# A change to a kernel

A Trainium2 kernel in raw Bass. Each change is traced through the code before it is run; then its result is given, and at the end why.

## The inputs

From the reference program:

~~~python
kernel_name = 'mk_decoder_preln_d1_seqx_r8_9339b6'
~~~

The reference program's inputs, by name, type and shape:

~~~text
x: float32 [16, 256, 128]
ctx_768: float32 [16, 1601, 96]
L0_attn_w_q: float32 [128, 128]
L0_attn_b_q: float32 [128]
L0_attn_w_k: float32 [128, 128]
L0_attn_b_k: float32 [128]
L0_attn_w_v: float32 [128, 128]
L0_attn_b_v: float32 [128]
L0_attn_w_out: float32 [128, 128]
L0_attn_b_out: float32 [128]
L0_xattn_Wq: float32 [128, 1024]
L0_xattn_Wk: float32 [96, 1024]
L0_xattn_Wv: float32 [96, 1024]
L0_xattn_Wo: float32 [1024, 128]
L0_xattn_bo: float32 [128]
L0_ffn_attention_mask: float32 [4, 1, 512, 512]
L0_ffn_position_ids: int32 [4, 512]
L0_ffn_router_w: float32 [128, 1]
L0_ffn_router_b: float32 [1]
L0_ffn_wq: float32 [128, 128]
L0_ffn_wk: float32 [128, 128]
L0_ffn_wv: float32 [128, 128]
L0_ffn_wo: float32 [128, 128]
L0_ffn_w1: float32 [128, 512]
L0_ffn_w2: float32 [512, 128]
L0_ffn_ln1: float32 [128]
L0_ffn_ln2: float32 [128]
~~~

## The kernel

This version passes the check below. Parts that the changes do not touch are left out, as marked.

~~~python
from contextlib import ExitStack
import numpy as np
import concourse.bass as bass
from concourse import mybir
F32 = mybir.dt.float32
BF16 = mybir.dt.bfloat16
I32 = mybir.dt.int32
ALU = mybir.AluOpType
ACT = mybir.ActivationFunctionType
AX_X = mybir.AxisListType.X
P = 128
B, S, D = 16, 256, 128
T = S // P
NC, DC = 1601, 96
H, DH = 16, 64
KT = 13
KP = -(-NC // KT)
KFULL = NC - (KP - 1) * KT
HP = H // 2
W2 = 2 * S
TILES = HP * KT
# ... lines 22 to 27 left out
LN_EPS, RMS_EPS = 1e-5, 1e-6
ROPE_BASE = 10000.0
PRING = 8
AV_LAG = 4
# ... lines 32 to 34 left out
class Engine:
    def __init__(self, eng, sem):
        self.eng, self.sem, self.n, self.seen = eng, sem, 0, {}
    def did(self, ins):
        self.n += 1
        ins.then_inc(self.sem, 1)
        return Mark(self.sem, self.n)
    def wait(self, *marks):
        for m in marks:
            if m is not None and self.seen.get(id(m.sem), 0) < m.value:
                self.eng.wait_ge(m.sem, m.value)
                self.seen[id(m.sem)] = m.value
# ... lines 47 to 53 left out
def build(nc, a, out):
    with ExitStack() as ctx:
        regions = [ctx.enter_context(ExitStack())]
        def sb(name, shape, dt=F32):
            return regions[-1].enter_context(nc.sbuf_tensor(name, shape, dt))
        def sem(name):
            return ctx.enter_context(nc.semaphore(name))
        PE = Engine(nc.tensor, sem("pe_steps"))
        AC = Engine(nc.scalar, sem("act_steps"))
        VE = Engine(nc.vector, sem("dve_steps"))
        PO = Engine(nc.gpsimd, sem("pool_steps"))
# ... lines 65 to 67 left out
        def load(key, dst, src, eng=sp):
            if key not in arrival:
                arrival[key] = Arrival(sem("in_" + key))
            return arrival[key].of(eng.dma_start(dst, src))
        PS = ctx.enter_context(nc.psum_tensor("PS", [P, 8, 512], F32))
        ident = sb("ident", [P, P])
# ... lines 74 to 81 left out
        wqT = sb("wqT", [P, P])
        wkT = sb("wkT", [P, P])
        wv = sb("wv", [P, P])
        woutT = sb("woutT", [P, P])
        wvo = sb("wvo", [P, P])
        cols = sb("cols", [P, 3])
        brow = sb("brow", [P, P])
        xbo = sb("xbo", [P, P])
        crow = sb("crow", [P, P])
        big = {n: (n, [P, HP, D if n in ("xWqT", "xWo") else DC]) for n in ("xWqT", "xWkT", "xWvT", "xWo")}
# ... lines 92 to 96 left out
        ln1r = sb("ln1r", [P, P])
        ln2r = sb("ln2r", [P, P])
        rwr = sb("rwr", [P, P])
        rbc = sb("rbc", [P, 1])
        posi = sb("posi", [P, MB, T], I32)
        msk = sb("msk", [P, MB, T, S])
        X = sb("X", [P, B * T, D])
        X3 = sb("X3", [P, B * T, D + 2])
# ... lines 105 to 115 stand in the diff
                    w_in = load("w", cols[:, i:i + 1], a[n].rearrange("(p o) -> p o", o=1), act)
                for n, t in (("b_out", brow), ("xbo", xbo), ("ln1", ln1r), ("ln2", ln2r)):
# ... lines 118 to 135 stand in the diff
        Cl = [sb(f"Cl{i}", [KP, KT, DC], BF16) for i in range(2)]
        ChT = [sb(f"ChT{i}", [DC + 2, KT, KP], BF16) for i in range(2)]
# ... lines 138 to 163 stand in the diff
            sp_wait = (c_split.get(b - 1),)
            SP.wait(*sp_wait)
            load("ctx", Cf[0:KP - 1, :, :], c[b, 0:last, :].rearrange("(p t) d -> p t d", t=KT))
            load("ctx", Cf[KP - 1:KP, 0:KFULL, :],
                 c[b, last:NC, :].rearrange("(o t) d -> o t d", o=1))
            return load("ctx", Cf[KP - 1:KP, KFULL:KT, :],
                        c[b, NC - (KT - KFULL):NC, :].rearrange("(o t) d -> o t d", o=1))
        c_split = {}
        ctx_in = {0: load_context(0)}
        for n, t in (("wq", fwq[:, 0, :]), ("wk", fwq[:, 1, :]), ("wv", fwv[:, :]), ("wo", fwo[:, :]),
                     ("w1", fw1[:, :]), ("w2", fw2[:, :, :])):
            src = a["f" + n]
            fw_in = load("fw", t, src.rearrange("(j p) n -> p j n", p=P) if n == "w2" else src)
        fw_in = load("fw", posi[:, :, :], a["position_ids"][:, 0:S].rearrange("b (p t) -> p b t", t=T))
        for mb in range(MB):
            fw_in = load("fw", msk[:, mb, :, :],
                         a["attention_mask"][mb, 0, 0:S, 0:S].rearrange("(p t) n -> p t n", t=T))
        def const(ins):
            m = PO.did(ins)
            PO.wait(m)
            return m
        const(pool.memset(ident[:, :], 0.0))
        const(pool.memset(identb[:, :], 0.0))
        const(pool.memset(lower[:, :, :, :], 1.0))
        m0 = const(pool.memset(headmask[:, :], 1.0))
        m0 = const(pool.memset(blockmask[:, :], 1.0))
        PO.wait(m0)
        for t in (ident, identb):
            ident_ready = const(pool.affine_select(out=t[:, :], in_=t[:, :], compare_op=ALU.not_equal, fill=1.0,
                                                    base=0, pattern=[[-1, P]], channel_multiplier=1))
        consts = const(pool.memset(minus_half[:, :], -0.5))
        for i in range(FD // 2):
            inv = float(np.float32(1.0) / np.power(np.float32(ROPE_BASE), np.float32(2 * i / FD)))
            const(pool.memset(inv_freq[:, i:i + 1], inv))
        for t in range(T):
            const(pool.affine_select(out=lower[:, t, :, :], in_=lower[:, t, :, :], compare_op=ALU.is_gt, fill=0.0,
                                      base=t, pattern=[[-1, T], [-T, P]], channel_multiplier=T))
        m1 = const(pool.affine_select(out=headmask[:, :], in_=headmask[:, :], compare_op=ALU.is_ge, fill=0.0,
                                       base=0, pattern=[[-FD, FH]], channel_multiplier=1))
        m2 = const(pool.affine_select(out=blockmask[:, :].rearrange("p (h d) -> p h d", d=FD),
# ... lines 204 to 206 left out
        PO.wait(m1, m2)
        const(pool.affine_select(out=headmask[:, :], in_=headmask[:, :], compare_op=ALU.is_ge, fill=0.0,
                                  base=FD - 1, pattern=[[FD, FH]], channel_multiplier=-1))
        const(pool.affine_select(out=blockmask[:, :].rearrange("p (h d) -> p h d", d=FD),
                                  in_=blockmask[:, :].rearrange("p (h d) -> p h d", d=FD),
                                  compare_op=ALU.is_ge, fill=0.0,
                                  base=31, pattern=[[32, 4], [0, FD]], channel_multiplier=-1))
        m3 = const(pool.iota(sloti[:, :], pattern=[[1, CAP]], base=0, channel_multiplier=0))
        PO.wait(m3)
        m4 = const(pool.tensor_copy(slots[:, :], sloti[:, :]))
        PO.wait(m4)
        const(pool.memset(slots[:, NSEL:CAP], -1.0))
# ... lines 219 to 227 stand in the diff
            PO.wait(m)
            return PO.did(pool.tensor_tensor(dst, dst, minus_half[:, 0:n], ALU.pow))
        PE.wait(w_in, ident_ready)
        pe.matmul(PS[:, 0, 0:P], wv[:, :], woutT[:, :], start=True, stop=True)
        made = PE.did(pe.matmul(PS[:, 1, 0:P], cols[:, 2:3].to_broadcast([P, P]), woutT[:, :], start=True, stop=True))
        VE.wait(made, w_in)
# ... lines 234 to 241 stand in the diff
                r = slice(DH * even, DH * even + DH)
                for j in range(4):
                    c = j * P
                    pe.matmul(PS[:, banks[even], c:c + DC], big["xWqT"][r, 4 * q + j, :], big["xWkT"][r, 4 * q + j, :],
                              start=True, stop=True)
# ... lines 247 to 389 stand in the diff
        PH = PF[:, :, :].bitcast(BF16).rearrange("p r (n w) -> p r n w", w=2)[:, :, :, 1]
# ... lines 391 to 402 stand in the diff
        x_marks = {}
        def split_context(b):
            i = b % 2
            PO.wait(ctx_in[b], av_used.get(b - 2), c_tr.get(b - 2))
            m = PO.did(pool.tensor_copy(Ch[i][:, :, 0:DC], Cf[:, :, :]))
            PO.wait(m)
            c_split[b] = PO.did(pool.tensor_tensor(Cl[i][:, :, :], Cf[:, :, :], Ch[i][:, :, 0:DC], ALU.subtract))
        c_tr, c_ready = {}, {}
        def transpose_context(b, part, t0, t1):
            i = b % 2
            src, dst = (Ch, ChT) if part == 0 else (Cl, ClT)
            bank = PS[0:DC, 7, :].bitcast(BF16)
            PE.wait(c_split[b], small_free[0], ident_ready)
            for t in range(t0, t1):
                m = pe.transpose(bank[:, (t - t0) * KP:(t - t0 + 1) * KP], src[i][:, t, 0:DC], identb[0:KP, 0:KP])
            c_tr[b] = PE.did(m)
            AC.wait(c_tr[b], st_used.get(b - 2), consts)
            m = AC.did(act.activation(dst[i][0:DC, t0:t1, :],
                                      bank[:, 0:(t1 - t0) * KP].rearrange("p (t k) -> p t k", k=KP), ACT.Copy))
            small_free[0] = c_ready[b] = m
# ... lines 423 to 431 stand in the diff
            hi = AC.did(act.activation(AH[i][0:DC, cols_], PS[0:DC, 7, :], ACT.Copy))
            VE.wait(hi)
            m = VE.did(dve.tensor_tensor(AL[i][:, cols_], PS[0:DC, 7, :], AH[i][0:DC, cols_], ALU.subtract))
# ... lines 435 to 441 stand in the diff
                m = pe.matmul(PS[:, MAXB[k] + n, 0:NKEY], AH[i][0:DC, ht * P:(ht + 1) * P], keys[:, c:c + NKEY],
                              start=True, stop=True)
            m = PE.did(m)
            max_used[b] = m
# ... lines 446 to 473 stand in the diff
            m = PE.did(pe.matmul(o, ClT[i][:, t, :], AH[i][0:DC, cols_], start=False, stop=True))
            st_used[b] = m
            AC.wait(m, av_done.get(n - PRING))
            exp_done[n] = st_free[k] = AC.did(act.activation(PF[:, r, :], o, ACT.Exp))
            if n % 2:
                VE.wait(exp_done[n], av_done.get(n - PRING))
                lo_done[n] = lo_done[n - 1] = VE.did(dve.tensor_tensor(
                    PL[:, r - 1:r + 1, :], PF[:, r - 1:r + 1, :], PH[:, r - 1:r + 1, :], ALU.subtract))
        def values_tile(n):
            b, hp, t = n // TILES, n % TILES // KT, n % KT
            i, r = b % 2, n % PRING
            rows = KP if t < KFULL else KP - 1
            PE.wait(exp_done[n], c_split[b])
            if t == 0:
                PE.wait(acc_free[0])
            c_hi, c_lo = Ch[i][0:rows, t, :], Cl[i][0:rows, t, :]
            pe.matmul(PS[0:DC + 1, 6, :], c_hi, PH[0:rows, r, :], start=(t == 0), stop=False)
            pe.matmul(PS[0:DC, 6, :], c_lo, PH[0:rows, r, :], start=False, stop=False)
            PE.wait(lo_done[n])
            m = PE.did(pe.matmul(PS[0:DC + 1, 6, :], c_hi, PL[0:rows, r, :], start=False, stop=(t == KT - 1)))
            av_done[n] = av_used[b] = m
# ... lines 495 to 523 stand in the diff
                                                    scale=1.0, scalar=0.0, op0=ALU.mult, op1=ALU.add,
# ... lines 525 to 536 stand in the diff
            VE.wait(sel_steps["row"], consts)
            for t in range(T):
                w = X3[:, T * b + t, D:D + 1]
                for j, op in enumerate((ALU.is_gt, ALU.is_ge)):
                    VE.did(dve.tensor_scalar(junk[:, 2 * t + j, :], row, w, None, op, ALU.add,
                                             accum_out=cnt[:, i, j, t:t + 1]))
                m = VE.did(dve.scalar_tensor_tensor(out=junk[:, 4 + t, :], in0=row, scalar=w,
                                                    in1=lower[:, t, :, :].rearrange("p u q -> p (u q)"),
                                                    op0=ALU.is_equal, op1=ALU.mult, accum_out=cnt[:, i, 2, t:t + 1]))
            small_free[0] = m
            VE.wait(m)
            VE.did(dve.tensor_tensor(rank[:, i, :], cnt[:, i, 0, :], cnt[:, i, 2, :], ALU.add))
            m = VE.did(dve.tensor_scalar(keep[:, i, :], cnt[:, i, 1, :], NSEL + 0.5, None, ALU.is_gt))
            VE.wait(m)
            for t in range(T):
                VE.did(dve.tensor_scalar(GT[:, T * b + t, :], slots[:, :], rank[:, i, t:t + 1], None, ALU.is_equal))
                m = VE.did(dve.scalar_tensor_tensor(out=X[:, T * b + t, :], in0=X3[:, T * b + t, 0:D],
# ... lines 554 to 577 stand in the diff
                split_context(b + 1)
# ... lines 579 to 605 stand in the diff
        for gq in range(NG):
            for b4 in range(4):
                for t in range(T):
                    tt = (4 * gq + b4) * T + t
                    r = slice(32 * b4, 32 * b4 + 32)
                    pe.matmul(PS[r, gq, 0:D + 2], GT[:, tt, :], X3[:, tt, :], start=(t == 0), stop=(t == T - 1))
                for t in range(T):
                    tt = (4 * gq + b4) * T + t
                    r = slice(32 * b4, 32 * b4 + 32)
                    m = pe.matmul(PS[r, 4 + gq, 0:S], GT[:, tt, :], msk[:, min(4 * gq + b4, MB - 1), t, :],
# ... lines 616 to 618 left out
            xs_ready = VE.did(dve.tensor_copy(XS[:, gq, :], PS[:, gq, 0:D + 2]))
            AC.wait(gathered)
            if gq == 0:
                mrow = sb("mrow", [P, NG, S])
            mrow_ready = AC.did(act.activation(mrow[:, gq, :], PS[:, 4 + gq, 0:S], ACT.Copy))
        ss = sb("ss", [P, 2, NG])
        hn = sb("hn", [P, NG, D])
        sq = sb("sq", [P, NG, D])
        def rmsnorm_rows(x_of, gain, which, after):
            VE.wait(after)
            for k in range(NG):
                m = VE.did(dve.tensor_tensor_reduce(out=sq[:, k, :], in0=x_of(k), in1=x_of(k), scale=1.0, scalar=0.0,
                                                    op0=ALU.mult, op1=ALU.add, accum_out=ss[:, which, k:k + 1]))
            r = rsqrt(ss[:, which, :], ss[:, which, :], NG, 1.0 / D, RMS_EPS, m)
            VE.wait(r)
            for k in range(NG):
                m = VE.did(dve.scalar_tensor_tensor(out=hn[:, k, :], in0=x_of(k), scalar=ss[:, which, k:k + 1],
                                                    in1=gain[:, :], op0=ALU.mult, op1=ALU.mult))
            return m
        def transpose_rows(dst, src_of, bank, after):
            PE.wait(*after)
            for k in range(NG):
                m = pe.transpose(PS[:, bank, k * P:(k + 1) * P], src_of(k), ident[:, :])
            m = PE.did(m)
            AC.wait(m)
# ... lines 644 to 653 left out
        VE.wait(xs_ready, consts)
# ... lines 655 to 661 left out
        for part in TURN:
# ... lines 663 to 674 left out
        AC.wait(m)
# ... lines 676 to 703 left out
        AC.wait(m)
# ... lines 705 to 709 left out
        AC.wait(hnT_ready)
# ... lines 711 to 729 left out
        PO.wait(qk_ready, trig_ready)
# ... lines 731 to 757 left out
        for gq in range(NG):
            for b4 in range(4):
                b = 4 * gq + b4
                VE.wait(fkT_ready, kx_used.get(b - 4))
# ... lines 762 to 780 left out
            AC.wait(m)
# ... lines 782 to 790 left out
        for gq in range(NG):
# ... lines 792 to 795 left out
            AC.wait(m)
# ... lines 797 to 824 left out
        PO.wait(sel_steps[B - 1])
# ... lines 826 to 840 left out
        for f in range(F // P):
            m = PE.did(pe.matmul(PS[:, tbank[f], :], fw1[:, f * P:(f + 1) * P], hn2T[:, :], start=True, stop=True))
            AC.wait(m)
# ... lines 844 to 858 left out
        for g2 in range(2):
# ... lines 860 to 873 left out
            last = stored.of(sp.dma_start(out_dram[:, 8 * g2:8 * g2 + 8, :, :], X4[:, 8 * g2:8 * g2 + 8, :, :]))
        SP.wait(last)
# ... lines 876 to 902 left out
~~~

## The check

Each version is built for the chip and then run in the instruction-level simulator with its race detector on. The run must end, and the outputs must be finite and agree with the reference within bounds. A version can fail by a data race, a semaphore race, a deadlock, NaN or inf, wrong values, a read of memory that it has not written, or a refusal by the build. The simulator fills memory that was never written with NaN and refuses most reads of bytes that still belong to an earlier tile.

## Change 1, to the kernel above

~~~diff
--- before.py
+++ after.py
@@ -105,11 +105,10 @@
         GT = sb("GT", [P, B * T, CAP])
         x_dram = a["x"].rearrange("b (p t) d -> p b t d", t=T)
         X4 = X[:, :, :].rearrange("p (b t) d -> p b t d", t=T)
-        NPAIR = B // 2
         x_in = []
-        for pr in range(NPAIR):
-            x_in.append(load(f"x{pr}", X4[:, 2 * pr:2 * pr + 2, :, :], x_dram[:, 2 * pr:2 * pr + 2, :, :]))
-            if pr == 0:
+        for b in range(B):
+            x_in.append(load(f"x{b}", X4[:, b, :, :], x_dram[:, b, :, :]))
+            if b == 0:
                 for n, t in (("w_qT", wqT), ("w_kT", wkT), ("w_v", wv), ("w_outT", woutT)):
                     w_in = load("w", t[:, :], a[n], act)
                 for i, n in enumerate(("b_q", "b_k", "b_v")):
@@ -118,18 +117,18 @@
                     w_in = load("w", t[:, :], a[n].rearrange("(o n) -> o n", o=1).to_broadcast([P, P]), act)
                 w_in = load("w", rwr[:, :], a["router_w"].rearrange("n o -> o n").to_broadcast([P, P]), act)
                 w_in = load("w", rbc[:, :], a["router_b"].rearrange("(o n) -> o n", o=1).to_broadcast([P, 1]), act)
-        stats = sb("stats", [P, 4, 6])
-        mv = sb("mv", [P, 2, 4, 2])
-        rstd = sb("rstd", [P, 2, 4])
+        stats = sb("stats", [P, 3, T, 6])
+        mv = sb("mv", [P, 3, T, 2])
+        rstd = sb("rstd", [P, 3, T])
         junk = sb("junk", [P, 8, S], BF16)
         cnt = sb("cnt", [P, 2, 3, T])
         wraw = sb("wraw", [P, 2, T])
         keep = sb("keep", [P, 2, T])
         rank = sb("rank", [P, 2, T])
         regions.append(ctx.enter_context(ExitStack()))
-        X2T = sb("X2T", [P, B, S])
-        G = sb("G", [P, H, DC])
-        M = sb("M", [DC + 1, H, D + 1])
+        X2T = sb("X2T", [P, 2, B, S], BF16)
+        G = sb("G", [P, 2, H, DC], BF16)
+        M = sb("M", [DC + 1, 2, H, D + 1], BF16)
         rxa = sb("rxa", [P, 2, T])
         Cf = sb("Cf", [KP, KT, DC])
         Ch = [sb(f"Ch{i}", [KP, KT, DC + 1], BF16) for i in range(2)]
@@ -138,26 +137,26 @@
         ClT = [sb(f"ClT{i}", [DC, KT, KP], BF16) for i in range(2)]
         AH = [sb(f"AH{i}", [DC + 2, H * S], BF16) for i in range(2)]
         AL = [sb(f"AL{i}", [DC, H * S], BF16) for i in range(2)]
-        U = [sb(f"U{i}", [DC + 1, W2]) for i in range(2)]
+        U = [sb(f"U{i}", [DC + 1, 2, W2], BF16) for i in range(2)]
         pmax = sb("pmax", [P, 2, H * T, 2])
         nmax = sb("nmax", [P, 2, H * T])
         mh = sb("mh", [H * T, P], BF16)
         ml = sb("ml", [H * T, P], BF16)
+        xn = sb("xn", [P, T, D])
+        xT = sb("xT", [P, S])
+        qT = sb("qT", [P, S])
+        kT = sb("kT", [P, S])
+        vp = sb("vp", [P, T, D])
+        nm = sb("nm", [P, T])
+        den = sb("den", [P, T])
+        rden = sb("rden", [P, T])
+        ex = sb("ex", [P, T, S])
+        exT = sb("exT", [P, T, T, P])
+        xn2 = sb("xn2", [P, T, D])
         regions.append(ctx.enter_context(ExitStack()))
         big = {n: sb(*v) for n, v in big.items()}
         for n in big:
             big_in = load("xw", big[n][:, :, :], a[n].rearrange("(j p) n -> p j n", p=P), act)
-        xn = sb("xn", [P, 2, 4, D])
-        xT = sb("xT", [P, 2, W2])
-        qT = sb("qT", [P, 2, W2])
-        kT = sb("kT", [P, 2, W2])
-        vp = sb("vp", [P, 2, 4, D])
-        nm = sb("nm", [P, 2, 4])
-        den = sb("den", [P, 2, 4])
-        rden = sb("rden", [P, 2, 4])
-        ex = sb("ex", [P, 2, T, S])
-        exT = sb("exT", [P, 2, T, T, P])
-        xn2 = sb("xn2", [P, 2, 4, D])
         def load_context(b):
             c = a["ctx_768"]
             last = (KP - 1) * KT
@@ -219,9 +218,8 @@
         for i in range(2):
             const(pool.memset(ChT[i][DC:DC + 2, :, :], 1.0))
             const(pool.memset(Ch[i][:, :, DC:DC + 1], 1.0))
-        m5 = const(pool.memset(M[:, :, :], 0.0))
-        PO.wait(m5)
-        consts = const(pool.memset(M[DC:DC + 1, :, D:D + 1], 1.0))
+        const(pool.memset(M[:, :, :, :], 0.0))
+        consts = const(pool.memset(M[DC:DC + 1, 0, :, D:D + 1], 1.0))
         def rsqrt(dst, var, n, scale, eps, after):
             PO.wait(after)
             m = PO.did(pool.tensor_scalar(dst, var, scale, eps, ALU.mult, ALU.add))
@@ -234,8 +232,8 @@
         VE.did(dve.tensor_copy(wvo[:, :], PS[:, 0, 0:P]))
         wvo_ready = VE.did(dve.tensor_tensor(crow[:, :], PS[:, 1, 0:P], brow[:, :], ALU.add))
         PE.wait(big_in, wvo_ready)
-        G2 = G[:, :, :].rearrange("p (j e) c -> p e j c", e=2)
-        M2 = M[:, :, :].rearrange("p (j e) c -> p e j c", e=2)
+        G2 = G[:, :, :, :].rearrange("p w (j e) c -> p w e j c", e=2)
+        M2 = M[:, :, :, :].rearrange("p w (j e) c -> p w e j c", e=2)
         for q in range(2):
             banks = ((2, 3, 4, 5), (6, 7, 0, 1))[q]
             for even in range(2):
@@ -247,143 +245,126 @@
                     mm = pe.matmul(PS[0:DC, banks[2 + even], c:c + D], big["xWvT"][r, 4 * q + j, :],
                                    big["xWo"][r, 4 * q + j, :], start=True, stop=True)
             made = PE.did(mm)
-            AC.wait(made)
+            AC.wait(made, consts)
             VE.wait(made, consts)
             for even in range(2):
                 g4 = PS[:, banks[even], :].rearrange("p (h c) -> p h c", c=P)[:, :, 0:DC]
                 m4_ = PS[0:DC, banks[2 + even], :].rearrange("p (h c) -> p h c", c=P)
-                g_done = AC.did(act.activation(G2[:, even, 4 * q:4 * q + 4, :], g4, ACT.Copy, scale=DH ** -0.5))
-                m_done = VE.did(dve.tensor_copy(M2[0:DC, even, 4 * q:4 * q + 4, 0:D], m4_))
-        weights_done = (g_done, m_done)
-        ln_turn = [0]
+                js = slice(4 * q, 4 * q + 4)
+                g_hi = AC.did(act.activation(G2[:, 0, even, js, :], g4, ACT.Copy, scale=DH ** -0.5))
+                m_hi = AC.did(act.activation(M2[0:DC, 0, even, js, 0:D], m4_, ACT.Copy))
+                VE.wait(g_hi, m_hi)
+                VE.did(dve.scalar_tensor_tensor(out=G2[:, 1, even, js, :], in0=g4, scalar=DH ** -0.5,
+                                                in1=G2[:, 0, even, js, :], op0=ALU.mult, op1=ALU.subtract))
+                weights_done = VE.did(dve.tensor_tensor(M2[0:DC, 1, even, js, 0:D], m4_,
+                                                        M2[0:DC, 0, even, js, 0:D], ALU.subtract))
         ln_last = {}
-        def layernorm(x_of, dst_of, n, after):
-            i = ln_turn[0] % 2
-            ln_turn[0] += 1
-            VE.wait(*after)
-            VE.wait(ln_last.get("stats"), ln_last.get(i))
-            for k in range(n):
-                m = VE.did(dve.bn_stats(stats[:, k, :], x_of(k)))
-            VE.wait(m)
-            for k in range(n):
-                m = VE.did(dve.bn_aggr(mv[:, i, k, :], stats[:, k, :]))
-            ln_last["stats"] = m
-            r = rsqrt(rstd[:, i, 0:n], mv[:, i, 0:n, 1], n, 1.0, LN_EPS, m)
-            VE.wait(r)
-            for k in range(n):
-                m = VE.did(dve.tensor_scalar(dst_of(k), x_of(k), mv[:, i, k, 0:1], rstd[:, i, k:k + 1],
-                                             ALU.subtract, ALU.mult))
-            ln_last[i] = m
+        def norm_stats(which, b, x_mark):
+            VE.wait(x_mark, ln_last.get(which))
+            for t in range(T):
+                m = VE.did(dve.bn_stats(stats[:, which, t, :], X[:, T * b + t, :]))
+            VE.wait(m)
+            for t in range(T):
+                m = VE.did(dve.bn_aggr(mv[:, which, t, :], stats[:, which, t, :]))
+            ln_last["rstd", which] = rsqrt(rstd[:, which, :], mv[:, which, :, 1], T, 1.0, LN_EPS, m)
+        def norm_apply(which, b, dst_of, dst_free=None):
+            VE.wait(ln_last["rstd", which], dst_free)
+            for t in range(T):
+                m = VE.did(dve.tensor_scalar(dst_of(t), X[:, T * b + t, :], mv[:, which, t, 0:1],
+                                             rstd[:, which, t:t + 1], ALU.subtract, ALU.mult))
+            ln_last[which] = m
             return m
-        st = [dict() for _ in range(NPAIR + 6)]
+        small_free = [weights_done]
         SA_SCALE = float(D) ** -0.5
-        def g(p, k):
-            return st[p].get(k) if p >= 0 else None
-        def sa_norm(p):
-            i = p % 2
-            st[p]["xn"] = layernorm(lambda k: X[:, 4 * p + k, :], lambda k: xn[:, i, k, :], 4,
-                                    (x_in[p], g(p - 2, "xT_made")))
-        def sa_project(p):
-            i = p % 2
-            PE.wait(st[p]["xn"], ident_ready, *weights_done, g(p - 1, "xT"), g(p - 1, "x2T_ev"))
-            for k in range(4):
-                m = pe.transpose(PS[:, 0, k * P:(k + 1) * P], xn[:, i, k, :], ident[:, :])
-            st[p]["xT_made"] = PE.did(m)
-            AC.wait(st[p]["xT_made"], g(p - 2, "v_made"))
-            st[p]["xT"] = AC.did(act.activation(xT[:, i, :], PS[:, 0, :], ACT.Copy))
-            PE.wait(st[p]["xT"], w_in, wvo_ready,
-                    g(p - 1, "q"), g(p - 1, "k"), g(p - 1, "v"))
-            q_made = PE.did(pe.matmul(PS[:, 1, :], wqT[:, :], xT[:, i, :], start=True, stop=True))
-            k_made = PE.did(pe.matmul(PS[:, 2, :], wkT[:, :], xT[:, i, :], start=True, stop=True))
-            for k in range(4):
-                m = pe.matmul(PS[:, 3, k * P:(k + 1) * P], xT[:, i, k * P:(k + 1) * P], wvo[:, :], start=True, stop=True)
-            st[p]["v_made"] = PE.did(m)
-            AC.wait(q_made, g(p - 2, "s_made"))
-            st[p]["q"] = AC.did(act.activation(qT[:, i, :], PS[:, 1, :], ACT.Identity, bias=cols[:, 0:1]))
-            VE.wait(k_made, g(p - 2, "s_made"))
-            st[p]["k"] = VE.did(dve.tensor_scalar(kT[:, i, :], PS[:, 2, :], cols[:, 1:2], None, ALU.add))
-            VE.wait(st[p]["v_made"], g(p - 2, "o_made"))
-            st[p]["v"] = VE.did(dve.tensor_copy(vp[:, i, :, :], PS[:, 3, :].rearrange("p (k d) -> p k d", d=D)))
-        def sa_scores(p):
-            i = p % 2
-            PE.wait(st[p]["q"], st[p]["k"])
-            for j in range(2):
-                PE.wait(g(p - 1, f"ex{j}"))
+        sa = {}
+        bo_added, x2T_ready = {}, {}
+        def sa_transpose(b):
+            PE.wait(sa["xn"], ident_ready, small_free[0])
+            for t in range(T):
+                m = pe.transpose(PS[:, 7, t * P:(t + 1) * P], xn[:, t, :], ident[:, :])
+            sa["xn_read"] = PE.did(m)
+            AC.wait(sa["xn_read"], sa.get("xT_read"))
+            small_free[0] = sa["xT"] = AC.did(act.activation(xT[:, :], PS[:, 7, 0:S], ACT.Copy))
+        def sa_query_key(b):
+            PE.wait(sa["xT"], w_in, small_free[0])
+            pe.matmul(PS[:, 7, 0:S], wqT[:, :], xT[:, :], start=True, stop=True)
+            m = PE.did(pe.matmul(PS[:, 7, S:2 * S], wkT[:, :], xT[:, :], start=True, stop=True))
+            VE.wait(m, sa.get("scores"))
+            q = VE.did(dve.tensor_scalar(qT[:, :], PS[:, 7, 0:S], cols[:, 0:1], SA_SCALE, ALU.add, ALU.mult))
+            AC.wait(m, q, sa.get("scores"))
+            small_free[0] = sa["qk"] = AC.did(act.activation(kT[:, :], PS[:, 7, S:2 * S], ACT.Identity,
+                                                             bias=cols[:, 1:2]))
+        def sa_value(b):
+            PE.wait(wvo_ready, small_free[0])
+            for t in range(T):
+                m = pe.matmul(PS[:, 7, t * P:(t + 1) * P], xT[:, t * P:(t + 1) * P], wvo[:, :], start=True, stop=True)
+            sa["xT_read"] = PE.did(m)
+            AC.wait(sa["xT_read"], sa.get("out"))
+            small_free[0] = sa["v"] = AC.did(act.activation(vp[:, :, :], PS[:, 7, 0:T * D].rearrange(
+                "p (t d) -> p t d", d=D), ACT.Copy))
+        def sa_scores(b):
+            PE.wait(sa["qk"], small_free[0])
+            for t in range(T):
+                m = pe.matmul(PS[:, 7, t * S:(t + 1) * S], qT[:, t * P:(t + 1) * P], kT[:, :], start=True, stop=True)
+            sa["scores"] = PE.did(m)
+            VE.wait(sa["scores"], sa.get("ex"))
+            m = VE.did(dve.tensor_reduce(nm[:, :], PS[:, 7, :].rearrange("p (t n) -> p t n", n=S), AX_X, ALU.max,
+                                         negate=True))
+            AC.wait(m, sa.get("ex_read"), sa.get("x1"))
+            for t in range(T):
+                m = AC.did(act.activation(ex[:, t, :], PS[:, 7, t * S:(t + 1) * S], ACT.Exp,
+                                          bias=nm[:, t:t + 1], accum_out=den[:, t:t + 1]))
+            small_free[0] = sa["ex"] = m
+        def sa_turn(b):
+            PE.wait(sa["ex"], small_free[0])
+            for kt in range(T):
                 for t in range(T):
-                    c = j * S + t * P
-                    m = pe.matmul(PS[:, 4 + j, t * S:(t + 1) * S], qT[:, i, c:c + P], kT[:, i, j * S:(j + 1) * S],
-                                  start=True, stop=True)
-                st[p]["s_made"] = PE.did(m)
-                VE.wait(st[p]["s_made"], g(p - 2, f"ex{j}"))
-                m = VE.did(dve.tensor_reduce(nm[:, i, 2 * j:2 * j + 2],
-                                             PS[:, 4 + j, :].rearrange("p (t n) -> p t n", n=S), AX_X, ALU.max,
-                                             negate=True))
-                PO.wait(m)
-                m = PO.did(pool.tensor_scalar(nm[:, i, 2 * j:2 * j + 2], nm[:, i, 2 * j:2 * j + 2], SA_SCALE, 0.0,
-                                              ALU.mult, ALU.add))
-                AC.wait(m, g(p - 1, f"exT_made{j}"), g(p - 2, "x1"))
-                for t in range(T):
-                    k = 2 * j + t
-                    m = AC.did(act.activation(ex[:, j, t, :], PS[:, 4 + j, t * S:(t + 1) * S], ACT.Exp,
-                                              bias=nm[:, i, k:k + 1], scale=SA_SCALE, accum_out=den[:, i, k:k + 1]))
-                st[p][f"ex{j}"] = m
-        def sa_output(p):
-            i = p % 2
-            for j in range(2):
-                PE.wait(st[p][f"ex{j}"], g(p - 1 if j == 0 else p, "exT"))
+                    c = (kt * T + t) * P
+                    m = pe.transpose(PS[:, 7, c:c + P], ex[:, t, kt * P:(kt + 1) * P], ident[:, :])
+            sa["ex_read"] = PE.did(m)
+            AC.wait(sa["ex_read"], sa.get("out"))
+            small_free[0] = sa["exT"] = AC.did(act.activation(
+                exT[:, :, :, :], PS[:, 7, :].rearrange("p (k t q) -> p k t q", k=T, t=T), ACT.Copy))
+            PO.wait(sa["xn"], wvo_ready)
+            for t in range(T):
+                m = PO.did(pool.tensor_tensor(X[:, T * b + t, :], X[:, T * b + t, :], crow[:, :], ALU.add))
+            sa["x+c"] = m
+        def sa_output(b):
+            PE.wait(sa["exT"], sa["v"], small_free[0])
+            for t in range(T):
                 for kt in range(T):
-                    for t in range(T):
-                        c = (kt * T + t) * P
-                        m = pe.transpose(PS[:, 6, c:c + P], ex[:, j, t, kt * P:(kt + 1) * P], ident[:, :])
-                st[p][f"exT_made{j}"] = PE.did(m)
-                AC.wait(st[p][f"exT_made{j}"], g(p - 1, "o_made"))
-                st[p]["exT"] = AC.did(act.activation(exT[:, j, :, :, :],
-                                                     PS[:, 6, :].rearrange("p (k t q) -> p k t q", k=T, t=T), ACT.Copy))
-                PE.wait(st[p]["exT"], st[p]["v"], g(p - 1, "x1"))
-                for t in range(T):
-                    for kt in range(T):
-                        m = pe.matmul(PS[:, 7, (2 * j + t) * P:(2 * j + t + 1) * P], exT[:, j, kt, t, :],
-                                      vp[:, i, 2 * j + kt, :], start=(kt == 0), stop=(kt == T - 1))
-                st[p]["o_made"] = PE.did(m)
-            PO.wait(st[p]["xn"], wvo_ready)
-            for k in range(4):
-                m = PO.did(pool.tensor_tensor(X[:, 4 * p + k, :], X[:, 4 * p + k, :], crow[:, :], ALU.add))
-            VE.wait(st[p]["ex1"], g(p - 2, "x1"))
-            r = VE.did(dve.reciprocal(rden[:, i, :], den[:, i, :]))
-            VE.wait(st[p]["o_made"], m, r)
-            for k in range(4):
-                m = VE.did(dve.scalar_tensor_tensor(out=X[:, 4 * p + k, :], in0=PS[:, 7, k * P:(k + 1) * P],
-                                                    scalar=rden[:, i, k:k + 1], in1=X[:, 4 * p + k, :],
+                    m = pe.matmul(PS[:, 7, t * P:(t + 1) * P], exT[:, kt, t, :], vp[:, kt, :],
+                                  start=(kt == 0), stop=(kt == T - 1))
+            sa["out"] = PE.did(m)
+            VE.wait(sa["ex"])
+            r = VE.did(dve.reciprocal(rden[:, :], den[:, :]))
+            VE.wait(sa["out"], sa["x+c"], r)
+            for t in range(T):
+                m = VE.did(dve.scalar_tensor_tensor(out=X[:, T * b + t, :], in0=PS[:, 7, t * P:(t + 1) * P],
+                                                    scalar=rden[:, t:t + 1], in1=X[:, T * b + t, :],
                                                     op0=ALU.mult, op1=ALU.add))
-            st[p]["x1"] = m
-        def sa_norm2(p):
-            i = p % 2
-            m = layernorm(lambda k: X[:, 4 * p + k, :], lambda k: xn2[:, i, k, :], 4,
-                          (st[p]["x1"], g(p - 2, "x2T_made")))
+            small_free[0] = sa["x1"] = m
+        def sa_norm2(b):
+            sa["xn2"] = m = norm_apply(1, b, lambda t: xn2[:, t, :], sa.get("xn2_read"))
             PO.wait(m)
-            for k in range(4):
-                st[p]["bo"] = PO.did(pool.tensor_tensor(X[:, 4 * p + k, :], X[:, 4 * p + k, :], xbo[:, :], ALU.add))
-            PE.wait(m, g(min(p + 3, NPAIR - 1), "xT"), g(p - 1, "x2T_ev"))
-            for k in range(4):
-                m = pe.transpose(PS[:, 0, k * P:(k + 1) * P], xn2[:, i, k, :], ident[:, :])
-            st[p]["x2T_made"] = PE.did(m)
-            AC.wait(st[p]["x2T_made"])
-            m = AC.did(act.activation(X2T[:, 2 * p:2 * p + 2, :],
-                                      PS[:, 0, :].rearrange("p (b s) -> p b s", s=S), ACT.Copy))
-            st[p]["x2T_ev"] = m
-            return m
-        x2T_ready = {}
-        for s in range(NPAIR + 3):
-            if s >= 3:
-                x2T_ready[s - 3] = sa_norm2(s - 3)
-            if s < NPAIR:
-                sa_norm(s)
-            if 0 <= s - 2 < NPAIR:
-                sa_output(s - 2)
-            if 0 <= s - 1 < NPAIR:
-                sa_scores(s - 1)
-            if s < NPAIR:
-                sa_project(s)
+            for t in range(T):
+                bo_added[b] = PO.did(pool.tensor_tensor(X[:, T * b + t, :], X[:, T * b + t, :], xbo[:, :], ALU.add))
+        def sa_finish(b):
+            PE.wait(sa["xn2"], small_free[0])
+            for t in range(T):
+                m = pe.transpose(PS[:, 7, t * P:(t + 1) * P], xn2[:, t, :], ident[:, :])
+            sa["xn2_read"] = PE.did(m)
+            AC.wait(sa["xn2_read"])
+            m = AC.did(act.activation(X2T[:, 0, b, :], PS[:, 7, 0:S], ACT.Copy))
+            VE.wait(m)
+            small_free[0] = x2T_ready[b] = VE.did(dve.tensor_tensor(X2T[:, 1, b, :], PS[:, 7, 0:S], X2T[:, 0, b, :],
+                                                                    ALU.subtract))
+        def self_attention(b):
+            def first_norm():
+                sa["xn"] = norm_apply(0, b, lambda t: xn[:, t, :], sa.get("xn_read"))
+            return [lambda: norm_stats(0, b, x_in[b]), first_norm] + [
+                lambda f=f: f(b) for f in (sa_transpose, sa_query_key, sa_value, sa_scores, sa_turn, sa_output)
+            ] + [lambda: norm_stats(1, b, sa["x1"]), lambda: sa_norm2(b), lambda: sa_finish(b)]
         regions.pop().close()
         PF = sb("PF", [KP, PRING, W2])
         PL = sb("PL", [KP, PRING, W2], BF16)
@@ -391,12 +372,9 @@
         MAXB = {0: 0, 1: 2}
         NQ = 4
         NKEY = KT * KP // NQ
-        small_free = [st[NPAIR - 1]["x1"]]
-        max_free = {0: st[NPAIR - 1]["x2T_ev"], 1: st[NPAIR - 1]["v"]}
-        max_free[0] = [st[NPAIR - 1]["x2T_ev"], st[NPAIR - 1]["q"], st[NPAIR - 1]["k"]]
-        max_free[1] = [st[NPAIR - 1]["v"], st[NPAIR - 1]["k"]]
-        st_free = {0: st[NPAIR - 1]["ex0"], 1: st[NPAIR - 1]["ex1"]}
-        acc_free = [st[NPAIR - 1]["exT"]]
+        max_free = {0: weights_done, 1: weights_done}
+        st_free = {0: weights_done, 1: weights_done}
+        acc_free = [weights_done]
         av_done, exp_done, lo_done = {}, {}, {}
         u_free = {0: None, 1: None}
         max_used, st_used, av_used = {}, {}, {}
@@ -423,9 +401,11 @@
         a_ready = {}
         def make_queries(b, hp):
             i = b % 2
-            PE.wait(x2T_ready[b // 2], small_free[0], g_done)
+            PE.wait(x2T_ready[b], small_free[0], weights_done)
             for j in range(2):
-                m = pe.matmul(PS[0:DC, 7, j * S:(j + 1) * S], G[:, 2 * hp + j, :], X2T[:, b, :], start=True, stop=True)
+                for n, (w, x) in enumerate(((0, 0), (0, 1), (1, 0))):
+                    m = pe.matmul(PS[0:DC, 7, j * S:(j + 1) * S], G[:, w, 2 * hp + j, :], X2T[:, x, b, :],
+                                  start=(n == 0), stop=(n == 2))
             m = PE.did(m)
             cols_ = slice(hp * W2, (hp + 1) * W2)
             AC.wait(m, st_used.get(b - 2))
@@ -435,7 +415,7 @@
             small_free[0] = a_ready[(b, hp)] = m
         def max_chunk(b, ht, half):
             i, k = b % 2, (2 * ht + half) % 2
-            PE.wait(c_ready[b], a_ready[(b, ht // 4)], *max_free[k])
+            PE.wait(c_ready[b], a_ready[(b, ht // 4)], max_free[k])
             keys = ChT[i][0:DC, :, :].rearrange("p t k -> p (t k)")
             for n in range(2):
                 c = (2 * half + n) * NKEY
@@ -446,28 +426,33 @@
             VE.wait(m)
             m = VE.did(dve.tensor_reduce(pmax[:, i, ht, half:half + 1], PS[:, MAXB[k]:MAXB[k] + 2, 0:NKEY],
                                          mybir.AxisListType.XY, ALU.max))
-            max_free[k] = [m]
-            x_marks["pmax"] = m
-        m_in = {}
-        def finish_max(b):
+            max_free[k] = m
+            pmax_done[b] = m
+        m_in, m_last, nmax_done, pmax_done = {}, [None], {}, {}
+        def reduce_max(b, h0, h1):
             i = b % 2
-            VE.wait(x_marks["pmax"])
-            m = VE.did(dve.tensor_reduce(nmax[:, i, :], pmax[:, i, :, :], AX_X, ALU.max, negate=True))
-            PE.wait(m, small_free[0])
-            m = PE.did(pe.transpose(PS[0:H * T, 7, 0:P], nmax[:, i, :], ident[:, :]))
-            AC.wait(m, m_in.get(b - 1))
-            hi = AC.did(act.activation(mh[:, :], PS[0:H * T, 7, 0:P], ACT.Copy))
-            VE.wait(hi, m_in.get(b - 1))
-            lo = VE.did(dve.tensor_tensor(ml[:, :], PS[0:H * T, 7, 0:P], mh[:, :], ALU.subtract))
+            VE.wait(pmax_done[b])
+            nmax_done[b] = VE.did(dve.tensor_reduce(nmax[:, i, T * h0:T * h1], pmax[:, i, T * h0:T * h1, :], AX_X,
+                                                    ALU.max, negate=True))
+        def place_max(b, h0, h1):
+            i, n = b % 2, T * (h1 - h0)
+            PE.wait(nmax_done[b], small_free[0])
+            m = PE.did(pe.transpose(PS[0:n, 7, 0:P], nmax[:, i, T * h0:T * h1], ident[:, :]))
+            AC.wait(m, m_last[0])
+            hi = AC.did(act.activation(mh[0:n, :], PS[0:n, 7, 0:P], ACT.Copy))
+            VE.wait(hi, m_last[0])
+            lo = VE.did(dve.tensor_tensor(ml[0:n, :], PS[0:n, 7, 0:P], mh[0:n, :], ALU.subtract))
             small_free[0] = lo
             SP.wait(hi, lo, st_used.get(b - 2))
-            load("negmax", AH[i][DC:DC + 1, :], mh[:, :])
-            m_in[b] = load("negmax", AH[i][DC + 1:DC + 2, :], ml[:, :])
+            load("negmax", AH[i][DC:DC + 1, h0 * S:h1 * S], mh[0:n, :])
+            m_last[0] = load("negmax", AH[i][DC + 1:DC + 2, h0 * S:h1 * S], ml[0:n, :])
+            for hp in range(h0 // 2, h1 // 2):
+                m_in[b, hp] = m_last[0]
         def scores_tile(n):
             b, hp, t = n // TILES, n % TILES // KT, n % KT
             i, k, r = b % 2, n % 2, n % PRING
             cols_ = slice(hp * W2, (hp + 1) * W2)
-            PE.wait(m_in[b], a_ready[(b, hp)], c_ready[b], st_free[k])
+            PE.wait(m_in[b, hp], a_ready[(b, hp)], c_ready[b], st_free[k])
             o = PS[0:KP, 4 + k, :]
             pe.matmul(o, ChT[i][:, t, :], AH[i][:, cols_], start=True, stop=False)
             pe.matmul(o, ChT[i][0:DC, t, :], AL[i][:, cols_], start=False, stop=False)
@@ -495,29 +480,33 @@
             if t == KT - 1:
                 k = (b * HP + hp) % 2
                 AC.wait(m, u_free[k])
-                acc_free[0] = u_ready[(b, hp)] = AC.did(act.activation(U[k][:, :], PS[0:DC + 1, 6, :], ACT.Copy))
+                hi = AC.did(act.activation(U[k][:, 0, :], PS[0:DC + 1, 6, :], ACT.Copy))
+                VE.wait(hi, u_free[k])
+                acc_free[0] = u_ready[(b, hp)] = VE.did(dve.tensor_tensor(U[k][:, 1, :], PS[0:DC + 1, 6, :],
+                                                                          U[k][:, 0, :], ALU.subtract))
         u_ready, x2_ready = {}, {}
         def project_head(b, h):
             k = (b * HP + h // 2) % 2
-            PE.wait(u_ready[(b, h // 2)], small_free[0], m_done)
+            PE.wait(u_ready[(b, h // 2)], small_free[0], weights_done)
             for t in range(T):
                 c = (h % 2) * S + t * P
-                m = pe.matmul(PS[:, 7, t * (D + 1):(t + 1) * (D + 1)], U[k][:, c:c + P], M[:, h, :],
-                              start=True, stop=True)
+                for n, (w, u) in enumerate(((0, 0), (1, 0), (0, 1))):
+                    m = pe.matmul(PS[:, 7, t * (D + 1):(t + 1) * (D + 1)], U[k][:, u, c:c + P], M[:, w, h, :],
+                                  start=(n == 0), stop=(n == 2))
             m = PE.did(m)
             u_free[k] = m
             o = PS[:, 7, 0:T * (D + 1)].rearrange("p (t n) -> p t n", n=D + 1)
             VE.wait(m, x_marks.get(("acc", h % 2)))
             m = VE.did(dve.reciprocal(rxa[:, h % 2, :], o[:, :, D]))
-            VE.wait(m, x_marks.get("acc"), st[b // 2]["bo"])
+            VE.wait(m, x_marks.get("acc"), bo_added[b])
             for t in range(T):
                 m = VE.did(dve.scalar_tensor_tensor(out=X[:, T * b + t, :], in0=o[:, t, 0:D],
                                                     scalar=rxa[:, h % 2, t:t + 1], in1=X[:, T * b + t, :],
                                                     op0=ALU.mult, op1=ALU.add))
             small_free[0] = x_marks["acc"] = x_marks[("acc", h % 2)] = x2_ready[b] = m
         sel_steps = {}
-        def select_norm(b):
-            m = layernorm(lambda k: X[:, T * b + k, :], lambda k: X3[:, T * b + k, 0:D], T, (x2_ready[b],))
+        def select_weights(b):
+            m = norm_apply(2, b, lambda t: X3[:, T * b + t, 0:D])
             VE.wait(m, w_in, fw_in)
             for t in range(T):
                 m = VE.did(dve.tensor_tensor_reduce(out=junk[:, 6 + t, 0:D], in0=X3[:, T * b + t, 0:D], in1=rwr[:, :],
@@ -525,12 +514,15 @@
                                                     accum_out=wraw[:, b % 2, t:t + 1]))
             VE.wait(m)
             VE.did(dve.tensor_copy(X3[:, T * b:T * b + T, D + 1], posi[:, min(b, MB - 1), :]))
-            m = VE.did(dve.tensor_scalar(X3[:, T * b:T * b + T, D], wraw[:, b % 2, :], rbc[:, 0:1], None, ALU.add))
-            PE.wait(m, small_free[0])
+            sel_steps["w"] = VE.did(dve.tensor_scalar(X3[:, T * b:T * b + T, D], wraw[:, b % 2, :], rbc[:, 0:1], None,
+                                                      ALU.add))
+        def select_row(b):
+            PE.wait(sel_steps["w"], small_free[0])
             for t in range(T):
                 m = pe.transpose(PS[:, 7, t * P:(t + 1) * P], X3[:, T * b + t, D:D + 1].to_broadcast([P, P]),
                                  ident[:, :])
             sel_steps["row"] = PE.did(m)
+            select_rank(b)
         def select_rank(b):
             i = b % 2
             row = PS[:, 7, 0:S]
@@ -554,24 +546,39 @@
                                                     scalar=keep[:, i, t:t + 1], in1=X[:, T * b + t, :],
                                                     op0=ALU.mult, op1=ALU.add))
             sel_steps[b] = m
-        def prepare(b):
-            todo = [lambda t0=t0, part=part: transpose_context(b, part, t0, min(t0 + 7, KT))
+        def maxima(b, h0, h1):
+            return [lambda ht=ht, half=half: max_chunk(b, ht, half) for ht in range(T * h0, T * h1)
+                    for half in range(2)] + [lambda: reduce_max(b, h0, h1), lambda: place_max(b, h0, h1)]
+        def transposes_of(b):
+            return [lambda t0=t0, part=part: transpose_context(b, part, t0, min(t0 + 7, KT))
                     for part in range(2) for t0 in (0, 7)]
-            todo += [lambda hp=hp: make_queries(b, hp) for hp in range(HP)]
-            todo += [lambda ht=ht, half=half: max_chunk(b, ht, half) for ht in range(H * T) for half in range(2)]
-            return todo + [lambda: finish_max(b)]
+        def queries_of(b, first, last):
+            return [lambda hp=hp: make_queries(b, hp) for hp in range(first, last)]
+        def mixed(*lists):
+            keyed = [((k + 0.5) / len(steps), n, step) for n, steps in enumerate(lists) for k, step in enumerate(steps)]
+            return [step for _, _, step in sorted(keyed, key=lambda x: x[:2])]
+        EARLY = 4
         split_context(0)
         ctx_in[1] = load_context(1)
         split_context(1)
-        for step in prepare(0):
+        for step in mixed(self_attention(0), transposes_of(0)) + queries_of(0, 0, 2) + maxima(0, 0, EARLY):
             step()
         TOTAL = B * TILES
-        START = AV_LAG + 8
+        START = AV_LAG + 6
+        END = TILES - 6
         for n in range(TOTAL + AV_LAG):
             b, k = n // TILES, n % TILES
             if k == 0 and b < B:
-                todo = prepare(b + 1) if b + 1 < B else []
-                given = 0
+                todo, given, start = [], 0, START
+                if b == 0:
+                    start = 0
+                    todo = queries_of(0, 2, HP)
+                    for h in range(EARLY, H, EARLY):
+                        todo += maxima(0, h, h + EARLY)
+                    todo = mixed(todo, self_attention(1))
+                if b + 1 < B:
+                    ahead = transposes_of(b + 1) + queries_of(b + 1, 0, HP) + maxima(b + 1, 0, H)
+                    todo += mixed(ahead, self_attention(b + 2)) if b + 2 < B else ahead
             if k == 0 and 1 <= b and b + 1 < B:
                 ctx_in[b + 1] = load_context(b + 1)
             if k == AV_LAG and 1 <= b and b + 1 < B:
@@ -579,27 +586,27 @@
             if n < TOTAL:
                 scores_tile(n)
             if n >= AV_LAG:
-                v = n - AV_LAG
-                values_tile(v)
+                values_tile(n - AV_LAG)
             if n < TOTAL:
-                want = max(0, min(len(todo), (k - START + 1) * len(todo) // (TILES - 8 - START)))
+                want = max(0, min(len(todo), (k - start + 1) * len(todo) // (END - start)))
                 while given < want:
                     todo[given]()
                     given += 1
-            w = n - AV_LAG - 3
-            for late, j in ((0, 0), (2, 1)):
-                w = n - AV_LAG - 2 - late
-                if w >= 0 and w % KT == KT - 1:
-                    project_head(w // TILES, 2 * (w % TILES // KT) + j)
-            w = n - AV_LAG - 8
-            if w >= 0 and w % TILES == TILES - 1:
-                select_norm(w // TILES)
-                select_rank(w // TILES)
+            done = n - AV_LAG - (KT - 1)
+            for late, j in ((2, 0), (4, 1)):
+                if done >= late and (done - late) % KT == 0:
+                    w = (done - late) // KT
+                    project_head(w // HP, 2 * (w % HP) + j)
+            for late, step in ((5, lambda q: norm_stats(2, q, x2_ready[q])), (7, select_weights), (10, select_row)):
+                w = n - AV_LAG - (TILES - 1) - late
+                if w >= 0 and w % TILES == 0:
+                    step(w // TILES)
         project_head(B - 1, H - 2)
         project_head(B - 1, H - 1)
-        select_norm(B - 1)
-        select_rank(B - 1)
-        every = [sel_steps[B - 1], small_free[0], acc_free[0], *max_free[0], *max_free[1], st_free[0], st_free[1]]
+        norm_stats(2, B - 1, x2_ready[B - 1])
+        select_weights(B - 1)
+        select_row(B - 1)
+        every = [sel_steps[B - 1], small_free[0], acc_free[0], max_free[0], max_free[1], st_free[0], st_free[1]]
         PE.wait(*every)
         regions.pop().close()
         XS = sb("XS", [P, NG, D + 2])
~~~

### Trace

1. Hunks in order.
- `x` loads: 8 pair loads become 16 loads, keys `x0`..`x15`.
- Buffers: `stats`, `mv`, `rstd` get a leading index of 3. `X2T`, `G`, `M`, `U` become bf16 hi/lo pairs. `xn`..`xn2` shrink and move from the innermost region to the middle one.
- `M` memsets: two planes, with the ones only in plane 0.
- Weight products: the ACT writes hi, the DVE writes lo; `weights_done` is one mark.
- Self attention: pair stages over banks 0-7 become per-batch steps, all on bank 7 through `small_free`.
- Bank marks: `max_free`, `st_free`, `acc_free` start at `weights_done`.
- `make_queries`, `project_head`: three bf16 matmuls per product.
- `finish_max` is split into `reduce_max`/`place_max` by head range; `m_in` is keyed `(b, hp)`.
- `select_norm` is split. The main loop gets mixed to-do lists and new lateness values; `every` is adapted.

2. Space. fp32 `X2T` was 16·256·4 = 16384 bytes; the pair is 2·16·256·2, the same. `G`, `M` and `U` also keep their size. The old inner region held eight 4096-byte buffers plus `big` (14336), about 47 KB. Now the middle region gains about 10.3 KB, above it sits either `big` (14336) or `PF`+`PL` (24576). The peak falls.

3. Reuse of `big` by `PF`/`PL`. `regions.pop().close()` now precedes all attention steps, but `xn`, `ex` and the rest are in the middle region and stay live. The first `PF` write is ACT Exp after `AC.wait(m, ...)`, with `m` a later PE mark than the matmuls that read `big`; the Trainium skill says matmuls complete in program order. `PL` waits on `exp_done`. Closed.

4. `M` contents. `const` waits on its own mark, so dropping `PO.wait(m5)` loses nothing. Row 96, column 128 of plane 0 is 1 and of plane 1 is 0. ACT and DVE write only `0:DC, 0:D`, after waiting on `consts`. The denominator is then U_hi·1 + U_hi·0 + U_lo·1, which is right.

5. Weight evacuation. For q=0, PE writes banks 2-5; for q=1, banks 6, 7, 0, 1. Banks 0 and 1 were read before `wvo_ready`, on which PE waits. Do ACT and DVE meet in a bank? DVE waits `g_hi, m_hi` before reading banks 2 and 4 while ACT moves to 3 and 5. The last `weights_done` follows every ACT read, so it frees all eight banks. DVE reads one PSUM operand and one SBUF operand: legal. The scale 0.125 is exact, so lo matches hi.

6. Norms. `stats` for `which` is rewritten only after `ln_last[which]`, the previous apply. `rsqrt` waits on the last `bn_aggr`, and the apply waits on `rstd`. The attention and selection norms use indices 0, 1 and 2, so interleaving them does not share rows.

7. Bank 7 in one attention pass. `sa_transpose`: PE waits `small_free[0]`, ACT empties, ACT's mark is the new one. `sa_query_key`: `AC.wait(m, q, ...)` puts ACT after the DVE read, so the ACT mark frees both. `sa_value`: ACT. `sa_scores`: the DVE maximum, then ACT waits on it and ends. `sa_turn`: ACT. `sa_output`: DVE. `sa_finish`: ACT, then DVE. Can another step enter in the middle? Each list item leaves the bank free before returning, and `select_row` calls `select_rank` itself before anything else is issued. Two accumulation groups are never open together: in `sa_output` t=0 finishes kt=1 before t=1 starts, and the three-term loops likewise finish each column range first.

8. Single buffers across batches. `xn` waits `xn_read`; `xT` waits `xT_read`, which follows the q/k matmuls on PE; `qT`, `kT` wait `scores`; `nm` waits `ex`; `ex` waits `ex_read`; `den` waits `x1`, after the reciprocal; `exT`, `vp` wait `out`; `xn2` waits `xn2_read`. `rden` is rewritten after a wait on `ex`, which itself followed `x1`. The bias read `cols[:, 1:2]` on ACT is covered through PE's `w_in`. Scaling (q+b) by `SA_SCALE` before the score matmul gives the old exponent.

9. `X` ownership. Pool adds `crow` after `xn`; DVE's output waits `x+c`; Pool adds `xbo` after the `xn2` apply; `project_head` waits `bo_added[b]`. Ordered for each batch.

10. To-do list of b=0. Queries 6, maxima 3·18 = 54, attention 11: 71 steps; then 78+11 = 89, total 160. Pace is (k+1)·160//98. Scores for hp=2 begin at n=26, when 26·160//98 = 42 steps are issued. `place_max(0,4,8)` is item 24 of 60 (key 0.392), with four attention steps ahead: position 28. For hp=4, n=52: 84 issued against 50 needed. For hp=6, n=78: all 71 issued. hp 0 and 1 come from the prologue. `x2T_ready[1]` exists before `queries_of(1, ...)`, since `self_attention(1)` ends within the first 71.

11. Later batches. k=97 gives 88/88, so the list is emptied before b+1. `split_context(b+1)` at k=4 precedes its transposes at k≥10, and `av_used[b-1]` is final there. b=14 has only `ahead`; b=15 has an empty list. Every wait names a mark already issued, so the issue order itself is a possible schedule and no cycle arises.

12. `negmax` semaphore. Could a later load fill an earlier wait? The Trainium skill warns that DMAs sharing a semaphore can do that. `place_max` makes ACT and DVE wait `m_last[0]`, and SP waits `hi, lo` before issuing, so the second pair (to 64) starts only after 32 was reached. The two within a pair are awaited only at their sum. The same waits protect `mh` and `ml`. For 4 heads, `mh[0:8, :]` holds 8·128 = 1024 elements, equal to `h0 * S:h1 * S`; row ht lands at ht·128 = h·256 + t·128. Correct.

13. Projection timing. `values_tile(12)` runs at n=16; heads 0 and 1 project at n=18 and 20. `U[k]` returns 26 tiles later with `u_free[k]` set. DVE's lo mark becomes both `u_ready` and `acc_free`, after ACT's hi. The last head of batch q projects at n=111+104q, `norm_stats` at 112, weights at 114, row at 117. The final n is 1667; w=127 would need 1669, so only the two explicit calls issue it, and selection of batch 15 would need 1672, so it too is issued once, after the loop.

14. Precision. Dropping lo·lo leaves relative errors near 2^-17, of the same kind as the existing `AH`/`AL` and `Ch`/`Cl` splits. The top-k choice could turn on a near tie; the printed code gives no margin, so a small risk of wrong values remains.

15. Region end. `PE.wait(*every)` covers the selection, bank 7, banks 0-6; `xs_ready` and `mrow` follow PE's gather. Uses in the left-out tail cannot be checked.

16. Weighing. No certain fault was found. The riskiest new access is the shared use of bank 7 by interleaved steps, closed by `PE.wait(..., small_free[0])` in each step together with a final reader that waits on the other one. The forecast is a pass, with precision in the selection as the main remaining risk.

Verdict before the run: it passes the check (chance of passing: 87 in 100).

### Result

The version passed the check.

## Why change 1 passed

A near version failed with a data race:

~~~text
RaceCondition: Single-core race (core 0)
WRITE(M) without proper synchronization with prior op WRITE(M) which is Pool instruction #31, but this WRITE is only synchronized with Pool instructions through #12.
Prior Instruction I-150 :  PL Memset wait:S[pool_steps]>=25 out=[dt.bfloat16@M_set:[[4128, 97], [1, 4128]]] mode=Const constant=0  update:S[pool_steps]++1
Current Instruction I-184 : ACT Activation out=[dt.bfloat16@M_set:[[4128, 96], [258, 4], [1, 128]]] in=[dt.float32@PS_set+2048:[[4096, 96], [1, 512]], 0, 1, 0] func=ActivationFunctionType.Copy  update:S[act_steps]++1
~~~

From that version to this one:

~~~diff
--- before.py
+++ after.py
@@ -246,5 +246,5 @@
                                    big["xWo"][r, 4 * q + j, :], start=True, stop=True)
             made = PE.did(mm)
-            AC.wait(made)
+            AC.wait(made, consts)
             VE.wait(made, consts)
             for even in range(2):
~~~

Before the change only the DVE wrote the data rows of `M`, and its `VE.wait(made, consts)` ordered it after Pool's memsets. The change makes the ACT a writer too: `m_hi = AC.did(act.activation(M2[0:DC, 0, even, js, 0:D], m4_, ACT.Copy))` fills plane 0. In this kernel an engine's wait orders only that engine and whatever later waits on a mark that it issued after that wait, so the DVE's wait does nothing for this earlier ACT write. `AC.wait(made, consts)` supplies the missing order: `consts` is the mark of the last `M` memset, and `const` makes Pool wait on each mark, so the zero fill is finished too.

The near version has `AC.wait(made)` only. Its message names the pair: Pool memset I-150 over the full 97 by 4128 elements of `M` with constant 0, against ACT Activation I-184, a Copy from `PS_set+2048` (bank 4, so the first `m_hi`) into `M`. The ACT was synchronized with Pool only through #12, while the memset is #31; the mark `made` carries no order after the `M` memsets. The rule that two writes by different engines to the same bytes need proper synchronization comes from the checker's message, and the Trainium skill's overview calls unsynchronized concurrent access to the same memory a real hazard. Whether the near version would give wrong data on a chip: not run.

The trace in hindsight. The forecast was right. Step 4 decided the place the near version breaks: it notes that ACT and DVE write `M` "after waiting on `consts`", though it does not stress that the ACT is a new writer. Step 16 ranked bank 7 as riskiest instead.

Recounted and holding: 71 and 89 steps, 42 issued against position 28, 84 against 50, lateness at n=111, 112, 114, 117, ends at 1669 and 1672, and 1024 elements in `mh[0:8, :]`.

Step 12 assumes how the left-out `Arrival` counts; step 15 leaves the tail open; step 14 leaves the precision margin open. The pass settles all three for the simulator and these inputs only.

To carry over. When a change gives a second engine a share of the writes to bytes that Pool initializes, check that this engine is ordered after the initialization, as by its own wait on the initialization's last mark or on a mark that another engine issued after such a wait; the wait that the first writer already had does not by itself cover it.
